# A change to a kernel

A Trainium2 kernel in Tile for eight cores. Each change is traced through the code before it is run; then its result is given, and at the end why.

## The inputs

From the reference program:

~~~python
kernel_name = 'mk_adj_resnorm_d4_adj_r2_aa7710'
~~~

The reference program's inputs, by name, type and shape, before any split over the cores:

~~~text
x: bfloat16 [64, 128, 128]
adj: bfloat16 [64, 128, 128]
L0_gnn_W: bfloat16 [128, 128]
L0_gnn_a: bfloat16 [256]
L1_gnn_W: bfloat16 [128, 128]
L1_gnn_a: bfloat16 [256]
L2_gnn_W_l: bfloat16 [128, 128]
L2_gnn_W_r: bfloat16 [128, 128]
L2_gnn_w_attn: bfloat16 [16]
L3_gnn_widths: bfloat16 [20]
L3_gnn_offsets: bfloat16 [20]
L3_gnn_w_in2f: bfloat16 [128, 128]
L3_gnn_fw1: bfloat16 [20, 128]
L3_gnn_fb1: bfloat16 [128]
L3_gnn_fw2: bfloat16 [128, 128]
L3_gnn_fb2: bfloat16 [128]
L3_gnn_ow1: bfloat16 [128, 128]
L3_gnn_ob1: bfloat16 [128]
L3_gnn_ow2: bfloat16 [128, 128]
L3_gnn_ob2: bfloat16 [128]
~~~

## The kernel

This version passes the check below.

~~~python
import math
import numpy as np
from concourse import mybir
BF = mybir.dt.bfloat16
F32 = mybir.dt.float32
OP = mybir.AluOpType
AF = mybir.ActivationFunctionType
AX = mybir.AxisListType
G8 = ("core_a", "core_b", "hbm")
def input_shard_spec():
    return {"x": (G8, None, None), "adj": (G8, None, None)}
POOL_M = ()
POOL_V = (2, 5, 8, 11, 14)
def kernel(tc, ins, outs):
    nc = tc.nc
    x_d, adj_d, out_d = ins["x"], ins["adj"], outs[0]
    V, S, P, T = nc.vector, nc.scalar, nc.gpsimd, nc.tensor
    import contextlib
    es = contextlib.ExitStack()
    with es:
        cp = es.enter_context(tc.sbuf_pool(name="const", bufs=1))
        wp = es.enter_context(tc.sbuf_pool(name="work", bufs=1))
        pp = es.enter_context(tc.psum_pool(name="ps", bufs=1))
        es.enter_context(tc.manual_schedule(engines={mybir.EngineType.Activation}))
        def ct(name, shape, dt):
            return cp.tile(shape, dt, name=name, tag=name)
        def wt(tag, shape, dt, bufs=1):
            return wp.tile(shape, dt, name=tag, tag=tag, bufs=bufs)
        def pm(shape=(128, 512), dt=F32):
            return pp.tile(list(shape), dt, name="m", tag="m", bufs=2)
        def pv():
            return pp.tile([128, 1024], F32, name="v", tag="v", bufs=1)
        def ph():
            return pp.tile([128, 1024], F32, name="h", tag="h", bufs=2)
        def mm(out, lhsT, rhs, start=True, stop=True):
            T.matmul(out, lhsT, rhs, start=start, stop=stop)
        x0 = ct("x0", [128, 8, 128], BF)
        nc.sync.dma_start(out=x0[:], in_=x_d[:, :, :].rearrange("b n f -> n b f"))
        A = ct("A", [128, 8, 128], BF)
        nc.scalar.dma_start(out=A[:], in_=adj_d[:, :, :].rearrange("b i j -> i b j"))
        ident_d = nc.inline_tensor(np.eye(128, dtype=np.float32), name="identc")
        blk_d = nc.inline_tensor(
            (np.arange(128)[:, None] // 16 == np.arange(8)[None, :]).astype(np.float32), name="blkc"
        )
        ident = ct("ident", [128, 128], BF)
        P.dma_start(out=ident[:], in_=ident_d[:, :])
        blk = ct("blk", [128, 8], BF)
        P.dma_start(out=blk[:], in_=blk_d[:, :])
        def load(name, key, shape, src):
            t = ct(name, shape, BF)
            nc.sync.dma_start(out=t[:], in_=src)
            return t
        W0 = load("W0", None, [128, 128], ins["L0_gnn_W"][:, :])
        a0 = load("a0", None, [128, 2], ins["L0_gnn_a"][:].rearrange("(t f) -> f t", t=2))
        W1 = load("W1", None, [128, 128], ins["L1_gnn_W"][:, :])
        a1 = load("a1", None, [128, 2], ins["L1_gnn_a"][:].rearrange("(t f) -> f t", t=2))
        Wl = load("Wl", None, [128, 128], ins["L2_gnn_W_l"][:, :])
        Wr = load("Wr", None, [128, 128], ins["L2_gnn_W_r"][:, :])
        wcol = ct("wcol", [128, 1], BF)
        for h in range(8):
            nc.sync.dma_start(
                out=wcol[16 * h : 16 * h + 16, :], in_=ins["L2_gnn_w_attn"][:].rearrange("(f o) -> f o", o=1)
            )
        win = load("win", None, [128, 128], ins["L3_gnn_w_in2f"][:, :])
        fw2 = load("fw2", None, [128, 128], ins["L3_gnn_fw2"][:, :])
        ow1 = load("ow1", None, [128, 128], ins["L3_gnn_ow1"][:, :])
        ow2 = load("ow2", None, [128, 128], ins["L3_gnn_ow2"][:, :])
        fb1 = load("fb1", None, [128, 1], ins["L3_gnn_fb1"][:].rearrange("(f o) -> f o", o=1))
        ob1 = load("ob1", None, [128, 1], ins["L3_gnn_ob1"][:].rearrange("(f o) -> f o", o=1))
        def rowb(name, src):
            t = ct(name, [128, 128], BF)
            nc.scalar.dma_start(
                out=t[:], in_=src[:].rearrange("(o f) -> o f", o=1).broadcast_to([128, 128])
            )
            return t
        fb2B = rowb("fb2B", ins["L3_gnn_fb2"])
        ob2B = rowb("ob2B", ins["L3_gnn_ob2"])
        wid = ct("wid", [128, 2], BF)
        V.memset(wid[:], 1.0)
        fw1p = ct("fw1p", [128, 4, 128], BF)
        V.memset(fw1p[:], 0.0)
        for q in range(4):
            nc.sync.dma_start(
                out=wid[32 * q : 32 * q + 20, 0:1], in_=ins["L3_gnn_widths"][:].rearrange("(f o) -> f o", o=1)
            )
            nc.sync.dma_start(
                out=wid[32 * q : 32 * q + 20, 1:2], in_=ins["L3_gnn_offsets"][:].rearrange("(f o) -> f o", o=1)
            )
            nc.sync.dma_start(out=fw1p[32 * q : 32 * q + 20, q, :], in_=ins["L3_gnn_fw1"][:, :])
        ones = ct("ones", [128, 128], BF)
        V.memset(ones[:], 1.0)
        halfpi = ct("halfpi", [128, 1], F32)
        V.memset(halfpi[:], math.pi / 2)
        mhalf = ct("mhalf", [128, 8], F32)
        V.memset(mhalf[:], -0.5)
        gs = ct("gs", [128, 1], F32)
        gb = ct("gb", [128, 1], F32)
        V.reciprocal(gs[:], wid[:, 0:1])
        V.tensor_scalar(gs[:], gs[:], math.sqrt(0.5), None, OP.mult)
        V.scalar_tensor_tensor(gb[:], gs[:], -1.0, wid[:, 1:2], OP.mult, OP.mult)
        fb1f = ct("fb1f", [128, 1], F32)
        V.tensor_copy(fb1f[:], fb1[:])
        ob1f = ct("ob1f", [128, 1], F32)
        V.tensor_copy(ob1f[:], ob1[:])
        wf = ct("wf", [128, 1], F32)
        V.tensor_copy(wf[:], wcol[:])
        wblk = ct("wblk", [128, 8], BF)
        V.tensor_scalar(wblk[:], blk[:], wf[:], None, OP.mult)
        wblk25 = ct("wblk25", [128, 8], BF)
        V.tensor_scalar(wblk25[:], wblk[:], 0.25, None, OP.mult)
        w125 = ct("w125", [128, 8], F32)
        V.tensor_scalar(w125[:], wblk[:], 1.25, None, OP.mult)
        def transp(src, name):
            ps = pm((128, 128), BF)
            T.transpose(ps[:], src, ident[:])
            t = ct(name, [128, 128], BF)
            V.tensor_copy(t[:], ps[:])
            return t
        W0T = transp(W0[:], "W0T")
        W1T = transp(W1[:], "W1T")
        WlT = transp(Wl[:], "WlT")
        WrT = transp(Wr[:], "WrT")
        def wrep(WT, a, t, name):
            ps = pm((128, 128))
            mm(ps[:], WT[:], a[:, t : t + 1].broadcast_to([128, 128]))
            r = ct(name, [128, 128], BF)
            V.tensor_copy(r[:], ps[:])
            return r
        w0i = wrep(W0T, a0, 0, "w0i")
        w0j = wrep(W0T, a0, 1, "w0j")
        w1i = wrep(W1T, a1, 0, "w1i")
        w1j = wrep(W1T, a1, 1, "w1j")
        def crow(w, bB, name):
            ps = pm((128, 128))
            mm(ps[:], ones[:], w[:])
            r = ct(name, [128, 128], BF)
            V.scalar_tensor_tensor(r[:], ps[:], -math.log(2.0), bB[:], OP.mult, OP.add)
            return r
        cB = crow(fw2, fb2B, "cB")
        c2B = crow(ow2, ob2B, "c2B")
        AT = ct("AT", [128, 8, 128], BF)
        rcT = ct("rcT", [128, 8, 128], BF)
        m15 = ct("m15", [128, 8, 128], BF)
        m30 = ct("m30", [128, 8, 128], BF)
        x1 = ct("x1", [128, 8, 128], BF)
        x2 = ct("x2", [128, 8, 128], BF)
        x3 = ct("x3", [128, 8, 128], BF)
        def transpose_g(src, g0, n, tag):
            ps = pm((128, n * 128), BF)
            for k in range(n):
                T.transpose(ps[:, k * 128 : k * 128 + 128], src[:, g0 + k, :], ident[:])
            t = wt(tag, [128, n, 128], BF, bufs=2)
            V.tensor_copy(t[:], ps[:].rearrange("p (g q) -> p g q", g=n))
            return t
        def layer_norm(s, n, out):
            st = wt("st", [128, 4, 6], F32, bufs=2)
            for k in range(n):
                V.bn_stats(st[:, k, :], s[:, k, :])
            sm = wt("sm", [128, 4, 2], F32, bufs=2)
            V.tensor_tensor(sm[:, :n], st[:, :n, 1:3], st[:, :n, 4:6], OP.add)
            dm = wt("dm", [128, 4], F32, bufs=2)
            V.tensor_tensor(dm[:, :n], st[:, :n, 1], st[:, :n, 4], OP.subtract)
            V.tensor_tensor(dm[:, :n], dm[:, :n], dm[:, :n], OP.mult)
            V.scalar_tensor_tensor(dm[:, :n], sm[:, :n, 1], 1.0 / 32, dm[:, :n], OP.mult, OP.add)
            V.tensor_scalar(dm[:, :n], dm[:, :n], 0.25, 1e-5, OP.mult, OP.add)
            mean = wt("mean", [128, 4], F32, bufs=2)
            V.tensor_scalar(mean[:, :n], sm[:, :n, 0], 0.5, None, OP.mult)
            rs = wt("rs", [128, 4], F32, bufs=2)
            P.tensor_tensor(rs[:, :n], dm[:, :n], mhalf[:, :n], OP.pow)
            for k in range(n):
                V.tensor_scalar(
                    out[:, k, :], s[:, k, :], mean[:, k : k + 1], rs[:, k : k + 1], OP.subtract, OP.mult
                )
        def prep(h):
            g0 = 4 * h
            sl = slice(g0, g0 + 4)
            ps = pm((128, 512), BF)
            for k in range(4):
                T.transpose(ps[:, k * 128 : k * 128 + 128], A[:, g0 + k, :], ident[:])
            V.tensor_copy(AT[:, sl, :], ps[:].rearrange("p (g q) -> p g q", g=4))
            V.tensor_scalar(m15[:, sl], A[:, sl], 0.0, -1e15, OP.is_le, OP.mult)
            V.tensor_scalar(m30[:, sl], A[:, sl], 0.0, -1e30, OP.is_equal, OP.mult)
        def prep_rc():
            rt = wt("rt", [128, 8, 128], F32)
            V.scalar_tensor_tensor(rt[:], AT[:], -1.0, AT[:], OP.mult, OP.max)
            V.tensor_scalar(rt[:], rt[:], 5.0, None, OP.min)
            S.activation(rt[:], rt[:], AF.Sin, bias=halfpi[:], scale=-math.pi / 5)
            V.tensor_scalar(rcT[:], rt[:], 0.5, 0.5, OP.mult, OP.add)
        fts = {}
        def gauss(b):
            d = wt("dB", [128, 4096], BF, bufs=1)
            for q in range(4):
                nc.sync.dma_start(
                    out=d[32 * q : 32 * q + 32, :],
                    in_=adj_d[b, 32 * q : 32 * q + 32, :]
                    .rearrange("i j -> (i j)")
                    .rearrange("(o e) -> o e", o=1)
                    .broadcast_to([32, 4096]),
                )
            f = wt("f", [128, 4096], BF, bufs=3)
            S.activation(f[:], d[:], AF.Derivative_Erf, bias=gb[:], scale=gs[:])
            fts[b] = f
        L0 = {}
        def l0_a(h):
            g0 = 4 * h
            xT = transpose_g(x0, g0, 4, "xT")
            z = pm()
            for k in range(4):
                o = z[:, k * 128 : k * 128 + 128]
                mm(o, xT[:, k, :], w0i[:], True, False)
                mm(o, w0j[:], xT[:, k, :], False, True)
            al = wt("fa", [128, 4, 128], F32, bufs=2)
            S.activation(al[:], z[:].rearrange("p (g q) -> p g q", g=4), AF.Tanh)
            hp = pm()
            for k in range(4):
                mm(hp[:, k * 128 : k * 128 + 128], xT[:, k, :], W0[:])
            hb = wt("hb", [128, 4, 128], BF, bufs=2)
            V.tensor_copy(hb[:], hp[:].rearrange("p (g q) -> p g q", g=4))
            V.tensor_tensor(al[:], al[:], m15[:, g0 : g0 + 4], OP.add)
            mx = wt("mx", [128, 4], F32, bufs=2)
            V.tensor_reduce(mx[:], al[:], AX.X, OP.max)
            V.tensor_tensor(al[:], al[:], mx[:, :, None].broadcast_to([128, 4, 128]), OP.subtract)
            L0[h] = (al, hb)
        def l0_b(h):
            g0 = 4 * h
            al, hb = L0[h]
            e = wt("e0", [128, 4, 128], BF, bufs=2)
            S.activation(e[:], al[:], AF.Exp)
            eT = transpose_g(e, 0, 4, "eT0")
            o = pm()
            for k in range(4):
                mm(o[:, k * 128 : k * 128 + 128], eT[:, k, :], hb[:, k, :])
            ds = pm((128, 8))
            for k in range(4):
                mm(ds[:, k : k + 1], eT[:, k, :], ones[:, 0:1])
                mm(ds[:, 4 + k : 5 + k], A[:, g0 + k, :], ones[:, 0:1])
            m = wt("m0", [128, 4], F32, bufs=2)
            V.tensor_scalar(m[:], ds[:, 4:8], 0.0, None, OP.is_equal)
            r = wt("r0", [128, 4], F32, bufs=2)
            V.reciprocal(r[:], ds[:, 0:4])
            rm = wt("rm0", [128, 4], F32, bufs=2)
            V.tensor_tensor(rm[:], r[:], m[:], OP.mult)
            V.tensor_tensor(r[:], r[:], rm[:], OP.subtract)
            V.tensor_scalar(m[:], m[:], 1.0, None, OP.add)
            xm = wt("fb", [128, 4, 128], F32, bufs=2)
            P.tensor_tensor(xm[:], x0[:, g0 : g0 + 4], m[:, :, None].broadcast_to([128, 4, 128]), OP.mult)
            s = wt("s", [128, 4, 128], F32, bufs=2)
            V.tensor_tensor(
                s[:], o[:].rearrange("p (g q) -> p g q", g=4), r[:, :, None].broadcast_to([128, 4, 128]), OP.mult
            )
            V.tensor_tensor(s[:], s[:], xm[:], OP.add)
            layer_norm(s, 4, x1[:, g0 : g0 + 4])
        def l1(h):
            g0 = 4 * h
            xT = transpose_g(x1, g0, 4, "xT")
            xTf = xT[:].rearrange("p g q -> p (g q)")
            sj = pm()
            mm(sj[:], w1j[:], xTf)
            smx = wt("smx", [128, 4], F32, bufs=2)
            V.tensor_reduce(smx[:], sj[:].rearrange("p (g q) -> p g q", g=4), AX.X, OP.max)
            si = pm()
            mm(si[:], w1i[:], xTf)
            t = wt("fa", [128, 4, 128], F32, bufs=2)
            V.tensor_tensor(
                t[:], si[:].rearrange("p (g q) -> p g q", g=4), smx[:, :, None].broadcast_to([128, 4, 128]), OP.add
            )
            sc = pm((128, 4))
            for k in range(4):
                mm(sc[:, k : k + 1], xT[:, k, :], w1j[:, 0:1])
            dl = wt("dl", [128, 4], F32, bufs=2)
            V.tensor_tensor(dl[:], sc[:], smx[:], OP.subtract)
            m1 = wt("fb", [128, 4, 128], F32, bufs=2)
            V.tensor_scalar(m1[:], t[:], 0.0, None, OP.min)
            V.tensor_scalar(t[:], t[:], 0.0, None, OP.max)
            U = wt("U", [128, 4, 128], BF, bufs=2)
            S.activation(U[:], m1[:], AF.Exp, scale=0.8)
            Vv = wt("Vv", [128, 4, 128], BF, bufs=2)
            S.activation(Vv[:], t[:], AF.Exp, scale=-0.8)
            cj = wt("cj", [128, 4], F32, bufs=2)
            S.activation(cj[:], dl[:], AF.Exp, scale=0.8)
            bj = wt("bj", [128, 4], BF, bufs=2)
            S.activation(bj[:], dl[:], AF.Exp, scale=0.2)
            hp = pm()
            for k in range(4):
                mm(hp[:, k * 128 : k * 128 + 128], xT[:, k, :], W1[:])
            hpv = hp[:].rearrange("p (g q) -> p g q", g=4)
            hb = wt("hb", [128, 4, 128], BF, bufs=2)
            V.tensor_copy(hb[:], hpv)
            hbj = wt("hbj", [128, 4, 128], BF, bufs=2)
            V.tensor_tensor(hbj[:], hpv, bj[:, :, None].broadcast_to([128, 4, 128]), OP.mult)
            E = wt("E1", [128, 4, 128], BF, bufs=2)
            for k in range(4):
                V.scalar_tensor_tensor(E[:, k, :], U[:, k, :], cj[:, k : k + 1], Vv[:, k, :], OP.mult, OP.max)
            o = pm()
            for k in range(4):
                mm(o[:, k * 128 : k * 128 + 128], E[:, k, :], hbj[:, k, :])
            ds = pm((128, 4))
            for k in range(4):
                mm(ds[:, k : k + 1], E[:, k, :], bj[:, k : k + 1])
            r = wt("r0", [128, 4], F32, bufs=2)
            V.reciprocal(r[:], ds[:])
            s = wt("s", [128, 4, 128], F32, bufs=2)
            V.tensor_tensor(
                s[:], o[:].rearrange("p (g q) -> p g q", g=4), r[:, :, None].broadcast_to([128, 4, 128]), OP.mult
            )
            xw = pm()
            for k in range(4):
                mm(xw[:, k * 128 : k * 128 + 128], AT[:, g0 + k, :], hb[:, k, :])
            V.tensor_tensor(s[:], s[:], xw[:].rearrange("p (g q) -> p g q", g=4), OP.add)
            V.scalar_tensor_tensor(s[:], s[:], 0.2, s[:], OP.mult, OP.max)
            V.tensor_tensor(s[:], s[:], x1[:, g0 : g0 + 4], OP.add)
            layer_norm(s, 4, x2[:, g0 : g0 + 4])
        Y = {}
        def l2(pr):
            g0 = 2 * pr
            xT = transpose_g(x2, g0, 2, "xT2")
            xTf = xT[:].rearrange("p g q -> p (g q)")
            grp = pm((128, 256))
            mm(grp[:], WrT[:], xTf)
            grT = wt("grT", [128, 2, 128], BF, bufs=2)
            V.tensor_copy(grT[:], grp[:].rearrange("p (g q) -> p g q", g=2))
            glp = pm((128, 256))
            mm(glp[:], WlT[:], xTf)
            ngD = wt("ngD", [128, 2, 128, 2], BF, bufs=2)
            V.tensor_scalar(
                ngD[:],
                glp[:].rearrange("p (g q) -> p g q", g=2)[:, :, :, None].broadcast_to([128, 2, 128, 2]),
                -1.0,
                None,
                OP.mult,
            )
            nw = wt("nw", [128, 8], F32, bufs=1)
            V.tensor_scalar(nw[:], w125[:], -1.0, None, OP.mult)
            g1p = pm((128, 256))
            for k in range(2):
                mm(g1p[:, k * 128 : k * 128 + 128], xT[:, k, :], WrT[:])
            g1 = wt("g1", [128, 2, 8, 17], BF, bufs=2)
            V.memset(g1[:, :, :, 16:17], 1.0)
            V.tensor_copy(g1[:, :, :, 0:16], g1p[:].rearrange("p (g h f) -> p g h f", g=2, h=8))
            yield
            ys = wt("ys", [128, 2, 8, 128], BF, bufs=1)
            for k in range(2):
                Dp = wt("Dp", [128, 128, 8], BF, bufs=2)
                P.tensor_tensor(
                    Dp[:],
                    ngD[:, k, :, 0:1].broadcast_to([128, 128, 8]),
                    nw[:, None, :].broadcast_to([128, 128, 8]),
                    OP.mult,
                )
                for jh in range(2):
                    e = pm((128, 64, 8))
                    mm(e[:], ones[:], Dp[:, 64 * jh : 64 * jh + 64, :], True, False)
                    mm(e[:], grT[:, k, :], wblk25[:, None, :].broadcast_to([128, 64, 8]), False, False)
                    for u in range(4):
                        j0 = 64 * jh + 16 * u
                        M = wt("M", [128, 16, 128], BF, bufs=3)
                        eng = P if (jh * 4 + u) in POOL_M else V
                        eng.tensor_tensor(
                            M[:].rearrange("p j (i t) -> p j i t", t=2),
                            grT[:, k, :].rearrange("p (i t) -> p i t", t=2)[:, None].broadcast_to([128, 16, 64, 2]),
                            ngD[:, k, j0 : j0 + 16, None, :].broadcast_to([128, 16, 64, 2]),
                            OP.max,
                        )
                        for jj in range(16):
                            mm(e[:, 16 * u + jj, :], M[:, jj, :], wblk[:], False, u == 3 and jj == 15)
                        yield
                    V.scalar_tensor_tensor(
                        ys[:, k, :, 64 * jh : 64 * jh + 64].rearrange("p h j -> p j h"),
                        e[:],
                        0.8,
                        A[:, g0 + k, 64 * jh : 64 * jh + 64, None].broadcast_to([128, 64, 8]),
                        OP.mult,
                        OP.mult,
                    )
                V.tensor_tensor(
                    ys[:, k], ys[:, k], m30[:, g0 + k, None, :].broadcast_to([128, 8, 128]), OP.add
                )
                mx = wt("mx2", [128, 8, 2], BF, bufs=2)
                V.tensor_reduce(mx[:, :, 0], ys[:, k], AX.X, OP.max)
                V.tensor_copy(mx[:, :, 1], mx[:, :, 0])
                V.tensor_tensor(
                    ys[:, k].rearrange("p h (j t) -> p h j t", t=2),
                    ys[:, k].rearrange("p h (j t) -> p h j t", t=2),
                    mx[:, :, None, :].broadcast_to([128, 8, 64, 2]),
                    OP.subtract,
                )
                yield
            S.activation(ys[:], ys[:], AF.Exp)
            yield
            o = pm((128, 2, 8, 17))
            for k in range(2):
                tp = pm((128, 8, 128), BF)
                for hh in range(8):
                    T.transpose(tp[:, hh, :], ys[:, k, hh, :], ident[:])
                eT = wt("eT", [128, 8, 128], BF, bufs=2)
                V.tensor_copy(eT[:], tp[:])
                for hh in range(8):
                    mm(o[:, k, hh, :], eT[:, hh, :], g1[:, k, hh, :])
            r = wt("r2", [128, 2, 8], F32, bufs=2)
            V.reciprocal(r[:], o[:, :, :, 16])
            s = wt("s2", [128, 2, 128], F32, bufs=2)
            V.tensor_tensor(
                s[:].rearrange("p g (h f) -> p g h f", h=8),
                o[:, :, :, 0:16],
                r[:, :, :, None].broadcast_to([128, 2, 8, 16]),
                OP.mult,
            )
            V.scalar_tensor_tensor(s[:], s[:], 0.2, s[:], OP.mult, OP.max)
            V.tensor_tensor(s[:], s[:], x2[:, g0 : g0 + 2], OP.add)
            layer_norm(s, 2, x3[:, g0 : g0 + 2])
            xT3 = transpose_g(x3, g0, 2, "xT2")
            yp = pm((128, 256))
            for k in range(2):
                mm(yp[:, k * 128 : k * 128 + 128], xT3[:, k, :], win[:])
            yb = wt("yb", [128, 2, 128], BF, bufs=2)
            V.tensor_copy(yb[:], yp[:].rearrange("p (g q) -> p g q", g=2))
            yc = wt("yc", [128, 2, 128], BF, bufs=2)
            V.tensor_tensor(yc[:], yb[:], cB[:, None, :].broadcast_to([128, 2, 128]), OP.mult)
            Y[pr] = (yb, yc)
            yield
        VP = {}
        def l3v(b):
            f = fts[b]
            vp = wt("vp", [128, 128, 128], BF, bufs=2)
            VP[b] = vp
            for u in range(16):
                i0 = 8 * u
                q = i0 // 32
                e0 = (i0 % 32) * 128
                hps = ph()
                for c in range(2):
                    mm(hps[:, c * 512 : c * 512 + 512], fw1p[:, q, :], f[:, e0 + c * 512 : e0 + c * 512 + 512])
                sp = wt("sp", [128, 8, 128], BF, bufs=3)
                S.activation(
                    sp[:].rearrange("p i j -> p (i j)"), hps[:], AF.Softplus, bias=fb1f[:], scale=math.sqrt(math.pi) / 2
                )
                v = pv()
                for i in range(8):
                    mm(v[:, i * 128 : i * 128 + 128], sp[:, i, :], fw2[:])
                rc = rcT[:, b, i0 : i0 + 8]
                if u in POOL_V:
                    vt = wt("vt", [128, 8, 128], BF, bufs=2)
                    S.activation(vt[:].rearrange("p i f -> p (i f)"), v[:], AF.Copy)
                    P.tensor_tensor(
                        vp[:, :, i0 : i0 + 8],
                        vt[:].rearrange("p i f -> p f i"),
                        rc[:, None, :].broadcast_to([128, 128, 8]),
                        OP.mult,
                    )
                else:
                    V.tensor_tensor(
                        vp[:, :, i0 : i0 + 8].rearrange("p f i -> p i f"),
                        v[:].rearrange("p (i f) -> p i f", i=8),
                        rc[:, :, None].broadcast_to([128, 8, 128]),
                        OP.mult,
                    )
                yield
        def l3f(pr):
            g0 = 2 * pr
            yb, yc = Y[pr]
            ag = wt("ag", [128, 2, 128], BF, bufs=2)
            for k in range(2):
                a = pm((128, 128))
                mm(a[:], rcT[:, g0 + k, :], yc[:, k, :], True, False)
                for ff in range(128):
                    mm(a[:, ff : ff + 1], VP[g0 + k][:, ff, :], yb[:, k, ff : ff + 1], False, ff == 127)
                V.tensor_copy(ag[:, k, :], a[:])
                yield
            agT = transpose_g(ag, 0, 2, "agT")
            hp = pm((128, 256))
            mm(hp[:], ow1[:], agT[:].rearrange("p g q -> p (g q)"))
            hs = wt("hs", [128, 2, 128], BF, bufs=2)
            S.activation(hs[:].rearrange("p g q -> p (g q)"), hp[:], AF.Softplus, bias=ob1f[:])
            yield
            o = pm((128, 2, 128))
            mm(o[:], ident[:], c2B[:, None, :].broadcast_to([128, 2, 128]), True, False)
            mm(o[:], ident[:], x3[:, g0 : g0 + 2], False, False)
            for k in range(2):
                mm(o[:, k, :], hs[:, k, :], ow2[:], False, k == 1)
            fin = fins[pr // 2]
            layer_norm(o, 2, fin[:, 2 * (pr % 2) : 2 * (pr % 2) + 2])
            yield
        fins = [ct("fin0", [128, 4, 128], BF), ct("fin1", [128, 4, 128], BF)]
        def gather(hf):
            ev = wt("dB", [128, 8, 512], BF, bufs=1)[:]
            with tc.collective(replica_groups=[list(range(8))], shared_outs=[ev], sems=1) as cc:
                (recv,) = cc.sems
                cc.remote_dma_broadcast_einops(
                    ev, fins[hf][:].rearrange("p g q -> p (g q)"), remote_sem=recv, repeat="R p f -> S p R f"
                )
                cc.wait_inc(recv, 16, acquire=[ev])
            for r in range(8):
                eng = nc.sync if r % 2 == 0 else nc.scalar
                eng.dma_start(
                    out=out_d[8 * r + 4 * hf : 8 * r + 4 * hf + 4].rearrange("g n f -> n g f"),
                    in_=ev[:, r].rearrange("p (g q) -> p g q", g=4),
                )
        def drain(*gens):
            gens = [[g, w, 0.0] for g, w in gens]
            while gens:
                for ent in list(gens):
                    ent[2] += ent[1]
                    while ent[2] >= 1:
                        ent[2] -= 1
                        try:
                            next(ent[0])
                        except StopIteration:
                            gens.remove(ent)
                            break
        def chain(*gs):
            for g in gs:
                yield from g
        prep(0)
        prep(1)
        prep_rc()
        l0_a(0)
        l0_a(1)
        l0_b(0)
        l0_b(1)
        for b in range(3):
            gauss(b)
        l1(0)
        l1(1)
        drain((l2(0), 1.0), (chain(l3v(0), l3v(1)), 1.6))
        for pr in range(1, 4):
            if pr == 1:
                gauss(3)
                gauss(4)
            if pr == 2:
                gauss(5)
                gauss(6)
            if pr == 3:
                gauss(7)
            drain(
                (l2(pr), 1.0),
                (chain(l3f(pr - 1), l3v(2 * pr), l3v(2 * pr + 1)), 1.6),
            )
            if pr == 2:
                gather(0)
        for _ in l3f(3):
            pass
        gather(1)
~~~

## The check

Each version is built for the chip and then run in the instruction-level simulator with its race detector on. The run must end, and the outputs must be finite and agree with the reference within bounds. A version can fail by a data race, a semaphore race, a deadlock, NaN or inf, wrong values, a read of memory that it has not written, or a refusal by the build. The simulator fills memory that was never written with NaN and refuses most reads of bytes that still belong to an earlier tile. Tile gives a tile its slot at its first write; tiles of one tag take their slots in the order in which the code first writes them, while other ready work may be reordered; a deadlock over slots is found when the kernel is built.

## Change 1, to the kernel above

~~~diff
--- before.py
+++ after.py
@@ -9,8 +9,8 @@
 G8 = ("core_a", "core_b", "hbm")
 def input_shard_spec():
     return {"x": (G8, None, None), "adj": (G8, None, None)}
-POOL_M = ()
-POOL_V = (2, 5, 8, 11, 14)
+POOL_S = (1, 4)
+POOL_N = (3, 6)
 def kernel(tc, ins, outs):
     nc = tc.nc
     x_d, adj_d, out_d = ins["x"], ins["adj"], outs[0]
@@ -27,9 +27,7 @@
         def wt(tag, shape, dt, bufs=1):
             return wp.tile(shape, dt, name=tag, tag=tag, bufs=bufs)
         def pm(shape=(128, 512), dt=F32):
-            return pp.tile(list(shape), dt, name="m", tag="m", bufs=2)
-        def pv():
-            return pp.tile([128, 1024], F32, name="v", tag="v", bufs=1)
+            return pp.tile(list(shape), dt, name="m", tag="m", bufs=4)
         def ph():
             return pp.tile([128, 1024], F32, name="h", tag="h", bufs=2)
         def mm(out, lhsT, rhs, start=True, stop=True):
@@ -42,6 +40,7 @@
         blk_d = nc.inline_tensor(
             (np.arange(128)[:, None] // 16 == np.arange(8)[None, :]).astype(np.float32), name="blkc"
         )
+        rm_d = nc.inline_tensor((np.arange(128)[:, None] % 32 < 20).astype(np.float32), name="rmc")
         ident = ct("ident", [128, 128], BF)
         P.dma_start(out=ident[:], in_=ident_d[:, :])
         blk = ct("blk", [128, 8], BF)
@@ -65,7 +64,6 @@
         fw2 = load("fw2", None, [128, 128], ins["L3_gnn_fw2"][:, :])
         ow1 = load("ow1", None, [128, 128], ins["L3_gnn_ow1"][:, :])
         ow2 = load("ow2", None, [128, 128], ins["L3_gnn_ow2"][:, :])
-        fb1 = load("fb1", None, [128, 1], ins["L3_gnn_fb1"][:].rearrange("(f o) -> f o", o=1))
         ob1 = load("ob1", None, [128, 1], ins["L3_gnn_ob1"][:].rearrange("(f o) -> f o", o=1))
         def rowb(name, src):
             t = ct(name, [128, 128], BF)
@@ -87,6 +85,20 @@
                 out=wid[32 * q : 32 * q + 20, 1:2], in_=ins["L3_gnn_offsets"][:].rearrange("(f o) -> f o", o=1)
             )
             nc.sync.dma_start(out=fw1p[32 * q : 32 * q + 20, q, :], in_=ins["L3_gnn_fw1"][:, :])
+            nc.sync.dma_start(
+                out=fw1p[32 * q + 20 : 32 * q + 21, q, :], in_=ins["L3_gnn_fb1"][:].rearrange("(o f) -> o f", o=1)
+            )
+        rmask = ct("rmask", [128, 1], BF)
+        P.dma_start(out=rmask[:], in_=rm_d[:, :])
+        fw2B = ct("fw2B", [128, 128, 128], BF)
+        for q in range(4):
+            nc.scalar.dma_start(
+                out=fw2B[32 * q : 32 * q + 32].rearrange("p g f -> p (g f)"),
+                in_=ins["L3_gnn_fw2"][:, :]
+                .rearrange("g f -> (g f)")
+                .rearrange("(o e) -> o e", o=1)
+                .broadcast_to([32, 16384]),
+            )
         ones = ct("ones", [128, 128], BF)
         V.memset(ones[:], 1.0)
         halfpi = ct("halfpi", [128, 1], F32)
@@ -96,10 +108,8 @@
         gs = ct("gs", [128, 1], F32)
         gb = ct("gb", [128, 1], F32)
         V.reciprocal(gs[:], wid[:, 0:1])
-        V.tensor_scalar(gs[:], gs[:], math.sqrt(0.5), None, OP.mult)
+        V.scalar_tensor_tensor(gs[:], gs[:], math.sqrt(0.5), rmask[:], OP.mult, OP.mult)
         V.scalar_tensor_tensor(gb[:], gs[:], -1.0, wid[:, 1:2], OP.mult, OP.mult)
-        fb1f = ct("fb1f", [128, 1], F32)
-        V.tensor_copy(fb1f[:], fb1[:])
         ob1f = ct("ob1f", [128, 1], F32)
         V.tensor_copy(ob1f[:], ob1[:])
         wf = ct("wf", [128, 1], F32)
@@ -142,6 +152,7 @@
         rcT = ct("rcT", [128, 8, 128], BF)
         m15 = ct("m15", [128, 8, 128], BF)
         m30 = ct("m30", [128, 8, 128], BF)
+        A2 = ct("A2", [128, 8, 128], BF)
         x1 = ct("x1", [128, 8, 128], BF)
         x2 = ct("x2", [128, 8, 128], BF)
         x3 = ct("x3", [128, 8, 128], BF)
@@ -149,7 +160,7 @@
             ps = pm((128, n * 128), BF)
             for k in range(n):
                 T.transpose(ps[:, k * 128 : k * 128 + 128], src[:, g0 + k, :], ident[:])
-            t = wt(tag, [128, n, 128], BF, bufs=2)
+            t = (st_ if n == 4 else wt)(tag, [128, n, 128], BF, bufs=2)
             V.tensor_copy(t[:], ps[:].rearrange("p (g q) -> p g q", g=n))
             return t
         def layer_norm(s, n, out):
@@ -180,6 +191,7 @@
             V.tensor_copy(AT[:, sl, :], ps[:].rearrange("p (g q) -> p g q", g=4))
             V.tensor_scalar(m15[:, sl], A[:, sl], 0.0, -1e15, OP.is_le, OP.mult)
             V.tensor_scalar(m30[:, sl], A[:, sl], 0.0, -1e30, OP.is_equal, OP.mult)
+            V.scalar_tensor_tensor(A2[:, sl], A[:, sl], 0.0, A[:, sl], OP.is_equal, OP.add)
         def prep_rc():
             rt = wt("rt", [128, 8, 128], F32)
             V.scalar_tensor_tensor(rt[:], AT[:], -1.0, AT[:], OP.mult, OP.max)
@@ -187,8 +199,8 @@
             S.activation(rt[:], rt[:], AF.Sin, bias=halfpi[:], scale=-math.pi / 5)
             V.tensor_scalar(rcT[:], rt[:], 0.5, 0.5, OP.mult, OP.add)
         fts = {}
-        def gauss(b):
-            d = wt("dB", [128, 4096], BF, bufs=1)
+        def gauss_load(b):
+            d = wt("f", [128, 4096], BF, bufs=4)
             for q in range(4):
                 nc.sync.dma_start(
                     out=d[32 * q : 32 * q + 32, :],
@@ -197,9 +209,32 @@
                     .rearrange("(o e) -> o e", o=1)
                     .broadcast_to([32, 4096]),
                 )
-            f = wt("f", [128, 4096], BF, bufs=3)
-            S.activation(f[:], d[:], AF.Derivative_Erf, bias=gb[:], scale=gs[:])
-            fts[b] = f
+            fts[b] = d
+        def gauss_act(b):
+            f = fts[b]
+            S.activation(f[:], f[:], AF.Derivative_Erf, bias=gb[:], scale=gs[:])
+        scr = wt("S", [128, 128, 128], BF, bufs=2)
+        scrf = scr[:].rearrange("p a b -> p (a b)")
+        soff = {}
+        top = [0]
+        def st_(tag, shape, dt, bufs=1):
+            n = 1
+            for v in shape[1:]:
+                n *= v
+            w = n * (2 if dt == F32 else 1)
+            if tag not in soff:
+                soff[tag] = [top[0], 0]
+                top[0] += 2 * ((w + 15) // 16 * 16)
+                assert top[0] <= 16384, tag
+            base, cnt = soff[tag]
+            soff[tag][1] += 1
+            o = base + (cnt % 2) * ((w + 15) // 16 * 16)
+            ap = scrf[:, o : o + w]
+            if dt == F32:
+                ap = ap.bitcast(F32)
+            if len(shape) == 3:
+                ap = ap.rearrange("p (a b) -> p a b", a=shape[1])
+            return ap
         L0 = {}
         def l0_a(h):
             g0 = 4 * h
@@ -209,22 +244,22 @@
                 o = z[:, k * 128 : k * 128 + 128]
                 mm(o, xT[:, k, :], w0i[:], True, False)
                 mm(o, w0j[:], xT[:, k, :], False, True)
-            al = wt("fa", [128, 4, 128], F32, bufs=2)
+            al = st_("fa", [128, 4, 128], F32, bufs=2)
             S.activation(al[:], z[:].rearrange("p (g q) -> p g q", g=4), AF.Tanh)
             hp = pm()
             for k in range(4):
                 mm(hp[:, k * 128 : k * 128 + 128], xT[:, k, :], W0[:])
-            hb = wt("hb", [128, 4, 128], BF, bufs=2)
+            hb = st_("hb", [128, 4, 128], BF, bufs=2)
             V.tensor_copy(hb[:], hp[:].rearrange("p (g q) -> p g q", g=4))
             V.tensor_tensor(al[:], al[:], m15[:, g0 : g0 + 4], OP.add)
-            mx = wt("mx", [128, 4], F32, bufs=2)
+            mx = st_("mx", [128, 4], F32, bufs=2)
             V.tensor_reduce(mx[:], al[:], AX.X, OP.max)
             V.tensor_tensor(al[:], al[:], mx[:, :, None].broadcast_to([128, 4, 128]), OP.subtract)
             L0[h] = (al, hb)
         def l0_b(h):
             g0 = 4 * h
             al, hb = L0[h]
-            e = wt("e0", [128, 4, 128], BF, bufs=2)
+            e = st_("e0", [128, 4, 128], BF, bufs=2)
             S.activation(e[:], al[:], AF.Exp)
             eT = transpose_g(e, 0, 4, "eT0")
             o = pm()
@@ -234,17 +269,17 @@
             for k in range(4):
                 mm(ds[:, k : k + 1], eT[:, k, :], ones[:, 0:1])
                 mm(ds[:, 4 + k : 5 + k], A[:, g0 + k, :], ones[:, 0:1])
-            m = wt("m0", [128, 4], F32, bufs=2)
+            m = st_("m0", [128, 4], F32, bufs=2)
             V.tensor_scalar(m[:], ds[:, 4:8], 0.0, None, OP.is_equal)
-            r = wt("r0", [128, 4], F32, bufs=2)
+            r = st_("r0", [128, 4], F32, bufs=2)
             V.reciprocal(r[:], ds[:, 0:4])
-            rm = wt("rm0", [128, 4], F32, bufs=2)
+            rm = st_("rm0", [128, 4], F32, bufs=2)
             V.tensor_tensor(rm[:], r[:], m[:], OP.mult)
             V.tensor_tensor(r[:], r[:], rm[:], OP.subtract)
             V.tensor_scalar(m[:], m[:], 1.0, None, OP.add)
-            xm = wt("fb", [128, 4, 128], F32, bufs=2)
+            xm = st_("fb", [128, 4, 128], F32, bufs=2)
             P.tensor_tensor(xm[:], x0[:, g0 : g0 + 4], m[:, :, None].broadcast_to([128, 4, 128]), OP.mult)
-            s = wt("s", [128, 4, 128], F32, bufs=2)
+            s = st_("s", [128, 4, 128], F32, bufs=2)
             V.tensor_tensor(
                 s[:], o[:].rearrange("p (g q) -> p g q", g=4), r[:, :, None].broadcast_to([128, 4, 128]), OP.mult
             )
@@ -256,39 +291,39 @@
             xTf = xT[:].rearrange("p g q -> p (g q)")
             sj = pm()
             mm(sj[:], w1j[:], xTf)
-            smx = wt("smx", [128, 4], F32, bufs=2)
+            smx = st_("smx", [128, 4], F32, bufs=2)
             V.tensor_reduce(smx[:], sj[:].rearrange("p (g q) -> p g q", g=4), AX.X, OP.max)
             si = pm()
             mm(si[:], w1i[:], xTf)
-            t = wt("fa", [128, 4, 128], F32, bufs=2)
+            t = st_("fa", [128, 4, 128], F32, bufs=2)
             V.tensor_tensor(
                 t[:], si[:].rearrange("p (g q) -> p g q", g=4), smx[:, :, None].broadcast_to([128, 4, 128]), OP.add
             )
             sc = pm((128, 4))
             for k in range(4):
                 mm(sc[:, k : k + 1], xT[:, k, :], w1j[:, 0:1])
-            dl = wt("dl", [128, 4], F32, bufs=2)
+            dl = st_("dl", [128, 4], F32, bufs=2)
             V.tensor_tensor(dl[:], sc[:], smx[:], OP.subtract)
-            m1 = wt("fb", [128, 4, 128], F32, bufs=2)
+            m1 = st_("fb", [128, 4, 128], F32, bufs=2)
             V.tensor_scalar(m1[:], t[:], 0.0, None, OP.min)
             V.tensor_scalar(t[:], t[:], 0.0, None, OP.max)
-            U = wt("U", [128, 4, 128], BF, bufs=2)
+            U = st_("U", [128, 4, 128], BF, bufs=2)
             S.activation(U[:], m1[:], AF.Exp, scale=0.8)
-            Vv = wt("Vv", [128, 4, 128], BF, bufs=2)
+            Vv = st_("Vv", [128, 4, 128], BF, bufs=2)
             S.activation(Vv[:], t[:], AF.Exp, scale=-0.8)
-            cj = wt("cj", [128, 4], F32, bufs=2)
+            cj = st_("cj", [128, 4], F32, bufs=2)
             S.activation(cj[:], dl[:], AF.Exp, scale=0.8)
-            bj = wt("bj", [128, 4], BF, bufs=2)
+            bj = st_("bj", [128, 4], BF, bufs=2)
             S.activation(bj[:], dl[:], AF.Exp, scale=0.2)
             hp = pm()
             for k in range(4):
                 mm(hp[:, k * 128 : k * 128 + 128], xT[:, k, :], W1[:])
             hpv = hp[:].rearrange("p (g q) -> p g q", g=4)
-            hb = wt("hb", [128, 4, 128], BF, bufs=2)
+            hb = st_("hb", [128, 4, 128], BF, bufs=2)
             V.tensor_copy(hb[:], hpv)
-            hbj = wt("hbj", [128, 4, 128], BF, bufs=2)
+            hbj = st_("hbj", [128, 4, 128], BF, bufs=2)
             V.tensor_tensor(hbj[:], hpv, bj[:, :, None].broadcast_to([128, 4, 128]), OP.mult)
-            E = wt("E1", [128, 4, 128], BF, bufs=2)
+            E = st_("E1", [128, 4, 128], BF, bufs=2)
             for k in range(4):
                 V.scalar_tensor_tensor(E[:, k, :], U[:, k, :], cj[:, k : k + 1], Vv[:, k, :], OP.mult, OP.max)
             o = pm()
@@ -297,9 +332,9 @@
             ds = pm((128, 4))
             for k in range(4):
                 mm(ds[:, k : k + 1], E[:, k, :], bj[:, k : k + 1])
-            r = wt("r0", [128, 4], F32, bufs=2)
+            r = st_("r0", [128, 4], F32, bufs=2)
             V.reciprocal(r[:], ds[:])
-            s = wt("s", [128, 4, 128], F32, bufs=2)
+            s = st_("s", [128, 4, 128], F32, bufs=2)
             V.tensor_tensor(
                 s[:], o[:].rearrange("p (g q) -> p g q", g=4), r[:, :, None].broadcast_to([128, 4, 128]), OP.mult
             )
@@ -350,12 +385,18 @@
                 for jh in range(2):
                     e = pm((128, 64, 8))
                     mm(e[:], ones[:], Dp[:, 64 * jh : 64 * jh + 64, :], True, False)
+                    mm(
+                        e[:],
+                        ident[:],
+                        m30[:, g0 + k, 64 * jh : 64 * jh + 64, None].broadcast_to([128, 64, 8]),
+                        False,
+                        False,
+                    )
                     mm(e[:], grT[:, k, :], wblk25[:, None, :].broadcast_to([128, 64, 8]), False, False)
                     for u in range(4):
                         j0 = 64 * jh + 16 * u
                         M = wt("M", [128, 16, 128], BF, bufs=3)
-                        eng = P if (jh * 4 + u) in POOL_M else V
-                        eng.tensor_tensor(
+                        V.tensor_tensor(
                             M[:].rearrange("p j (i t) -> p j i t", t=2),
                             grT[:, k, :].rearrange("p (i t) -> p i t", t=2)[:, None].broadcast_to([128, 16, 64, 2]),
                             ngD[:, k, j0 : j0 + 16, None, :].broadcast_to([128, 16, 64, 2]),
@@ -368,13 +409,10 @@
                         ys[:, k, :, 64 * jh : 64 * jh + 64].rearrange("p h j -> p j h"),
                         e[:],
                         0.8,
-                        A[:, g0 + k, 64 * jh : 64 * jh + 64, None].broadcast_to([128, 64, 8]),
+                        A2[:, g0 + k, 64 * jh : 64 * jh + 64, None].broadcast_to([128, 64, 8]),
                         OP.mult,
                         OP.mult,
                     )
-                V.tensor_tensor(
-                    ys[:, k], ys[:, k], m30[:, g0 + k, None, :].broadcast_to([128, 8, 128]), OP.add
-                )
                 mx = wt("mx2", [128, 8, 2], BF, bufs=2)
                 V.tensor_reduce(mx[:, :, 0], ys[:, k], AX.X, OP.max)
                 V.tensor_copy(mx[:, :, 1], mx[:, :, 0])
@@ -418,54 +456,60 @@
             V.tensor_tensor(yc[:], yb[:], cB[:, None, :].broadcast_to([128, 2, 128]), OP.mult)
             Y[pr] = (yb, yc)
             yield
-        VP = {}
-        def l3v(b):
+        SP = {}
+        def l3s(b):
             f = fts[b]
-            vp = wt("vp", [128, 128, 128], BF, bufs=2)
-            VP[b] = vp
+            sp = wt("S", [128, 128, 128], BF, bufs=2)
+            SP[b] = sp
             for u in range(16):
-                i0 = 8 * u
-                q = i0 // 32
-                e0 = (i0 % 32) * 128
                 hps = ph()
                 for c in range(2):
-                    mm(hps[:, c * 512 : c * 512 + 512], fw1p[:, q, :], f[:, e0 + c * 512 : e0 + c * 512 + 512])
-                sp = wt("sp", [128, 8, 128], BF, bufs=3)
+                    r = 2 * u + c
+                    mm(
+                        hps[:, c * 512 : c * 512 + 512],
+                        f[:, r * 128 : r * 128 + 128],
+                        fw1p[:].rearrange("p q g -> p (q g)"),
+                    )
                 S.activation(
-                    sp[:].rearrange("p i j -> p (i j)"), hps[:], AF.Softplus, bias=fb1f[:], scale=math.sqrt(math.pi) / 2
-                )
-                v = pv()
-                for i in range(8):
-                    mm(v[:, i * 128 : i * 128 + 128], sp[:, i, :], fw2[:])
-                rc = rcT[:, b, i0 : i0 + 8]
-                if u in POOL_V:
-                    vt = wt("vt", [128, 8, 128], BF, bufs=2)
-                    S.activation(vt[:].rearrange("p i f -> p (i f)"), v[:], AF.Copy)
-                    P.tensor_tensor(
-                        vp[:, :, i0 : i0 + 8],
-                        vt[:].rearrange("p i f -> p f i"),
-                        rc[:, None, :].broadcast_to([128, 128, 8]),
-                        OP.mult,
-                    )
-                else:
-                    V.tensor_tensor(
-                        vp[:, :, i0 : i0 + 8].rearrange("p f i -> p i f"),
-                        v[:].rearrange("p (i f) -> p i f", i=8),
-                        rc[:, :, None].broadcast_to([128, 8, 128]),
-                        OP.mult,
-                    )
+                    sp[:].rearrange("p g (q r) -> p r q g", q=4)[:, 2 * u : 2 * u + 2],
+                    hps[:].rearrange("p (r q g) -> p r q g", r=2, q=4),
+                    AF.Softplus,
+                    scale=math.sqrt(math.pi) / 2,
+                )
                 yield
+        def l3r(b):
+            sp = SP[b]
+            for c in range(8):
+                eng = P if c in POOL_S else V
+                eng.tensor_tensor(
+                    sp[:, 16 * c : 16 * c + 16],
+                    sp[:, 16 * c : 16 * c + 16],
+                    rcT[:, b, None, :].broadcast_to([128, 16, 128]),
+                    OP.mult,
+                )
+                yield
+        AG = {}
+        def l3n(b):
+            sp = SP[b]
+            yb, yc = Y[b // 2]
+            k = b % 2
+            if k == 0:
+                AG[b // 2] = wt("ag", [128, 2, 128], BF, bufs=2)
+            a = pm((128, 128))
+            mm(a[:], rcT[:, b, :], yc[:, k, :], True, False)
+            for c in range(8):
+                N = wt("N", [128, 16, 128], BF, bufs=3)
+                eng = P if c in POOL_N else V
+                eng.tensor_tensor(
+                    N[:], fw2B[:, 16 * c : 16 * c + 16], yb[:, k, None, :].broadcast_to([128, 16, 128]), OP.mult
+                )
+                for g in range(16):
+                    mm(a[:], sp[:, 16 * c + g, :], N[:, g, :], False, c == 7 and g == 15)
+                yield
+            V.tensor_copy(AG[b // 2][:, k, :], a[:])
         def l3f(pr):
             g0 = 2 * pr
-            yb, yc = Y[pr]
-            ag = wt("ag", [128, 2, 128], BF, bufs=2)
-            for k in range(2):
-                a = pm((128, 128))
-                mm(a[:], rcT[:, g0 + k, :], yc[:, k, :], True, False)
-                for ff in range(128):
-                    mm(a[:, ff : ff + 1], VP[g0 + k][:, ff, :], yb[:, k, ff : ff + 1], False, ff == 127)
-                V.tensor_copy(ag[:, k, :], a[:])
-                yield
+            ag = AG[pr]
             agT = transpose_g(ag, 0, 2, "agT")
             hp = pm((128, 256))
             mm(hp[:], ow1[:], agT[:].rearrange("p g q -> p (g q)"))
@@ -482,7 +526,7 @@
             yield
         fins = [ct("fin0", [128, 4, 128], BF), ct("fin1", [128, 4, 128], BF)]
         def gather(hf):
-            ev = wt("dB", [128, 8, 512], BF, bufs=1)[:]
+            ev = wt("f", [128, 8, 512], BF, bufs=4)[:]
             with tc.collective(replica_groups=[list(range(8))], shared_outs=[ev], sems=1) as cc:
                 (recv,) = cc.sems
                 cc.remote_dma_broadcast_einops(
@@ -510,6 +554,8 @@
         def chain(*gs):
             for g in gs:
                 yield from g
+        for b in range(4):
+            gauss_load(b)
         prep(0)
         prep(1)
         prep_rc()
@@ -517,26 +563,24 @@
         l0_a(1)
         l0_b(0)
         l0_b(1)
-        for b in range(3):
-            gauss(b)
+        for b in range(4):
+            gauss_act(b)
         l1(0)
         l1(1)
-        drain((l2(0), 1.0), (chain(l3v(0), l3v(1)), 1.6))
-        for pr in range(1, 4):
+        drain((l2(0), 1.0), (chain(l3s(0), l3s(1)), 1.6))
+        for pr in range(4):
             if pr == 1:
-                gauss(3)
-                gauss(4)
-            if pr == 2:
-                gauss(5)
-                gauss(6)
-            if pr == 3:
-                gauss(7)
+                for b in range(4, 8):
+                    gauss_load(b)
+                for b in range(4, 8):
+                    gauss_act(b)
+            nxt = chain(l3s(2 * pr + 2), l3s(2 * pr + 3)) if pr < 3 else iter(())
+            l2n = l2(pr + 1) if pr < 3 else iter(())
             drain(
-                (l2(pr), 1.0),
-                (chain(l3f(pr - 1), l3v(2 * pr), l3v(2 * pr + 1)), 1.6),
-            )
-            if pr == 2:
+                (chain(l3r(2 * pr), l3n(2 * pr), l3r(2 * pr + 1), l3n(2 * pr + 1), l3f(pr)), 1.0),
+                (l2n, 0.7),
+                (nxt, 1.0),
+            )
+            if pr == 1:
                 gather(0)
-        for _ in l3f(3):
-            pass
         gather(1)
~~~

### Trace

1. Hunks in order.
   - `POOL_M`/`POOL_V` become `POOL_S`/`POOL_N`.
   - PSUM tag `m` goes from 2 to 4 bufs; `v` is removed.
   - `rm_d` and `rmask` are new, and `fb1` is removed. `fw1p` gains row 32q+20. `fw2B` [128,128,128] BF is new, and `gs` is masked.
   - `A2` is new and is written in `prep`.
   - `transpose_g` uses `st_` for n == 4.
   - `gauss` is split into load and act, in place in tag `f` (4 bufs); `dB` is gone.
   - `scr` is one tile of tag `S` (2 bufs), and `st_` cuts it by hand. The layer 0/1 temporaries move into it.
   - In `l2`, `m30` is added by matmul and `A2` replaces `A`.
   - `l3v` becomes `l3s`, `l3r` and `l3n`; tag `N` (3 bufs) is new and `vp`, `sp`, `vt` go. `l3f` reads `AG`.
   - `gather` takes `ev` from `f`, and the main loop is reordered.

2. PSUM. `m` takes 4 × 2 KiB and `h` takes 2 × 4 KiB, which is 16 KiB, all 8 banks. With `v` gone this fits exactly.

3. Masked row. Are rows 20–31 of each group defined? `V.memset(wid[:], 1.0)` makes 1/wid = 1 there, and rmask makes gs = 0 and gb = -0. Derivative_Erf(0) = 2/√π, so row 20 contributes fb1·2/√π, and the softplus scale √π/2 returns fb1. Rows 21–31 meet zeros from `V.memset(fw1p[:], 0.0)`. The bias is right. The fp32-to-bf16 load of `rmask` is issued from gpsimd, the engine the Trainium skill's DMA page requires for a cast.

4. `st_` offsets, in bf16 elements. The eight bf16 tags (xT, hb, e0, eT0, U, Vv, hbj, E1) take 1024 each, 8192. The three F32 tags (fa, fb, s) take 2048 each, 6144. The eight small tags (mx, m0, r0, rm0, smx, dl, cj, bj) take 32 each, 256. Total 14592, under `assert top[0] <= 16384`. Bases are multiples of 16, so the F32 views are aligned. Each tag alternates two places, and a third use such as `fa` in `l1(0)` overwrites `l0_a(0)`'s bytes inside the same tracked tile, so WAR edges order it.

5. `S` slots. `scr` is first written in `l0_a(0)` and last used in `l1(1)`. `l3s(0)` takes the other slot, and `l3s(1)` waits for `scr`'s accessors, all earlier in the code. In the pr = 0 drain, `l3s(2)` waits for the last matmul of `l3n(0)` and `l3s(3)` for that of `l3n(1)`.
   Can the in-order Activation queue close a cycle? `l2(1)`'s Exp falls in segment 20, round 29 at weight 0.7, behind `l3s(3)`, while `l3n(1)` ends around round 33. The `l2` tail (`o`, `tp`) needs that Exp. The remaining `l3n(1)` work needs only `N`, the already written `sp`, and its already placed `a`. Only Activation has a manual schedule, so ready PE and Vector work can pass the waiting tail. No cycle appears.

6. `m` holders across yields: one `a`, one `e`, or else `o` with `tp`. Four slots leave room.

7. `f` slots. Tiles 0–3 are filled first. Tiles 4–7 need the readers `l3s(0..3)`, all emitted before pr = 1. `ev` of `gather(0)` is the ninth tile and needs tile 4's reader `l3s(4)`, emitted in the pr = 1 drain. The tenth, for `gather(1)`, needs `l3s(5)`. `fins[0]` is complete after `l3f(1)`, which is where `gather(0)` now stands.

8. Mathematics of layer 3. `hps` is [j, (q g)] for row i = 32q + r, with r = 2u + c. The Activation output view `p r q g` is [128,2,4,128], like its input. `rcT[j,i]` scales sp[j,g,i], N[j,g,f] = fw2[g,f]·yb[j,f], and summing over g and j gives the same aggregate as before. Trips u = 0, 7, 15 write r = 0–1, 14–15, 30–31 for four q, so all 128 columns are written before `l3r`.

9. Mask in layer 2. Where A = 0, A2 = 1 and e holds about -1e30, giving -0.8e30 and exp 0. An all-zero row is uniform both ways. Values stay finite. `m30` and `A2` are written in `prep`.

10. Space in SBUF. The change adds 32768 (`fw2B`) + 12288 (`N`) + 2048 (`A2`) and removes 6144 (`sp`), 4096 (`vt`) and about 28 KiB of layer 0/1 temporaries. `f` + `dB` and `vp` to `S` are even. Net growth is about 8 KiB, so does the total still fit?
    Const bytes per partition, small tiles padded to 32:
    - x0, A 4096; ident 256; blk 32; eight weights 2048; a0, a1 64; wcol, ob1 64; fb2B, ob2B 512, subtotal 7072.
    - wid, rmask 64; fw1p 1024; fw2B 32768, subtotal 40928.
    - ones 256; halfpi, mhalf, gs, gb, ob1f, wf, wblk, wblk25, w125 288, subtotal 41472.
    - four transposes 1024; four replicated 1024; cB, c2B 512, subtotal 44032.
    - AT, rcT, m15, m30, A2, x1, x2, x3 16384; fins 2048, total 62464.

11. Work bytes.
    - st 192; sm, dm, mean, rs 256; rt 4096; f 32768; S 65536, subtotal 102848.
    - xT2 1024; grT 1024; ngD 2048; nw 32; g1 1088; ys 4096; Dp 4096; M 12288, subtotal 128544.
    - mx2 64; eT 4096; r2 128; s2 2048; yb 1024; yc 1024; ag 1024, subtotal 137952.
    - N 12288; agT 1024; hs 1024, total 152288.
    Together 214752 bytes. The Trainium skill's SBUF page gives 224 KiB active less a 16 KiB descriptor scratch, about 208 KiB or 212992 bytes. The sum is 1760 bytes over. Without the padding of small tiles the saving is only a few hundred bytes, so the excess remains.

12. Can any tag shrink? Both pools stay open for the whole kernel. Every multi-buffered work tag is used at least as often as its bufs, and `rt`, used once, keeps its 4096 bytes. The old version, about 8 KiB smaller, sits near 206 KB and fits, consistent with the limit.

13. Weighing. Dataflow, PSUM, slots and arithmetic all close. The one fault is space: 214752 bytes against about 212992, met at build on every schedule. The margin is narrow and the limit is stated as approximate, which leaves some doubt. The forecast is that the build refuses the kernel for lack of SBUF.

Verdict before the run: the build refuses it (chance of passing: 30 in 100).

### Result

The version was refused by the build.

~~~text
ValueError: Not enough space for pool "work" with 148.71875 kb per partition, max_allocated=0 in MemoryType.SB. There was 146.84375 kb per partition left
Pool allocated at kernel.py:33
~~~

## Trying a fix

Step 11 found it: its 152288 work bytes are the message's 148.71875 kb. Only 146.84375 kb remain, so 1920 bytes are missing. `rt`, dead once `rcT` is written, holds 4096 bytes of its own; it can share tag `N`, whose slots are that size and first needed later.

~~~diff
--- before.py
+++ after.py
@@ -194,5 +194,5 @@
             V.scalar_tensor_tensor(A2[:, sl], A[:, sl], 0.0, A[:, sl], OP.is_equal, OP.add)
         def prep_rc():
-            rt = wt("rt", [128, 8, 128], F32)
+            rt = wt("N", [128, 8, 128], F32, bufs=3)
             V.scalar_tensor_tensor(rt[:], AT[:], -1.0, AT[:], OP.mult, OP.max)
             V.tensor_scalar(rt[:], rt[:], 5.0, None, OP.min)
~~~

The work pool falls by 4096 bytes to 148192, or 144.71875 kb, leaving 2.125 kb. Both shapes take 4096 bytes per partition, so no `N` slot grows. `rt` is written first in its tag and its last reader precedes every `l3n`, so no slot cycle arises. The risk left is a fault that the refusal hid: the reordered queues, the hand-cut `scr` or the tolerance of the bf16 products. Chance of passing: 85 in 100.

The patched version passed the check.

The run confirms that sharing `N` frees enough space; it was not run on a chip. The patch cures the fault for the check: `rt` loses its private 4096 bytes, 2176 stay spare, and every part of the change is kept. The first `N` tile in `rt`'s slot now waits for `rcT`, which layer 3 needs anyway. Another place, untested, is `N` itself: two slots instead of three would also free 4096 bytes.

## Why change 1 failed

Both pools, `cp` and `wp`, stay open for the whole kernel, so their tiles have to fit in each partition together; the message refuses `work` because it is larger than the space left per partition. Before the change `fw2B`, `N` and `A2` did not exist. Their 47104 bytes exceed the 39424 freed by `sp`, `vt` and the layer 0/1 temporaries by about 7.5 KiB, more than the earlier kernel had free.

On a chip. The build refuses this version, so no program exists and nothing reaches a chip.

The trace in hindsight. The forecast was right and reached the real cause. Steps 10 and 11 decided it: their work total is exact.

Step 11 is false in "1760 bytes over", repeated through step 13's "about 212992". The message gives a shortfall of 1920. With the constants counted at 62464, the space before both pools comes to 212832, 160 less than assumed; the printed code does not show where those 160 bytes go. The direction was not affected.

Step 12 is right that no tag of `work` shrinks with its shapes and `bufs` as written, but `rt` need not keep bytes of its own, as the patched version shows.

Step 5 is false in placing the Exp of `l2(1)` behind all of `l3s(3)`: in round 29 it stands behind trips 0 to 11 and ahead of trips 12 to 15. Step 6 is false in counting `o` and `tp` as held across yields: both are taken and last read within one segment of `l2`. Neither slip bears on the space. That version leaves the lines behind steps 3 to 9 otherwise unchanged and passes, so the simulator raises nothing there.

To carry over. When a change adds or moves tiles, as this one does with `fw2B` and `scr`, add up every tag of all SBUF pools open together as bytes times bufs, and leave a margin for a reserve that the printed code does not show.
